# A change to a kernel

A Trainium2 kernel in Tile for eight cores. Each change is traced through the code before it is run; then its result is given, and at the end why.

## The inputs

From the reference program:

~~~python
kernel_name = 'mk_flamingo_gated_d1_seqx_r4_610644'
~~~

The reference program's inputs, by name, type and shape, before any split over the cores:

~~~text
x: bfloat16 [1, 2048, 256]
ctx_1024: bfloat16 [1, 1601, 256]
g_xattn: bfloat16 [1]
g_ffn: bfloat16 [1]
L0_xattn_Wq: bfloat16 [256, 32]
L0_xattn_bq: bfloat16 [32]
L0_xattn_Wk: bfloat16 [256, 32]
L0_xattn_bk: bfloat16 [32]
L0_xattn_Wv: bfloat16 [256, 32]
L0_xattn_bv: bfloat16 [32]
L0_xattn_Wo: bfloat16 [32, 256]
L0_xattn_bo: bfloat16 [256]
L0_ffn_router_w: bfloat16 [256, 8]
L0_ffn_router_b: bfloat16 [8]
L0_ffn_w1: bfloat16 [8, 256, 1024]
L0_ffn_b1: bfloat16 [8, 1024]
L0_ffn_w2: bfloat16 [8, 1024, 256]
L0_ffn_b2: bfloat16 [8, 256]
~~~

## The kernel

This version passes the check below.

~~~python
import concourse.bass as bass
import concourse.tile as tile
from concourse import mybir
from concourse.dve_ops import TENSOR_ADD_SAT
from concourse.masks import make_identity
from concourse.kernels.custom_comms.mesh import tile_mesh_allgather_device, tile_mesh_alltoall_device
F32 = mybir.dt.float32
BF16 = mybir.dt.bfloat16
ACTF = mybir.ActivationFunctionType
ALU = mybir.AluOpType
AX = mybir.AxisListType
ENG = mybir.EngineType
S = 2048
SK = 1601
D = 256
NT = 13
E = 8
DFF = 1024
TOPK = 512
SCALE = 1.0 / (32.0 ** 0.5)
GROUPS = [list(range(8))]
NPASS = 6
SUM_LO, SUM_HI = 1e-20, 1e20
LOCAL = 577
KW = [128, 128, 128, 128, 128, 65]
CAP = 64
YW = 258
KWJ = [128, 128, 128, 128, 65] + [128] * 8
def input_shard_spec():
    return {"x": (None, ("core_a", "core_b", "hbm"), None)}
def kernel(tc, ins, outs):
    nc = tc.nc
    out = outs[0]
    ins = {k: v[:] for k, v in ins.items()}
    x = ins["x"][0]
    ctx = ins["ctx_1024"][0]
    with tc.sbuf_pool(name="const", bufs=1) as cp, \
            tc.sbuf_pool(name="work", bufs=2) as wp, \
            tc.manual_schedule(engines={ENG.PE, ENG.Activation, ENG.DVE, ENG.SP, ENG.Pool}):
        body(tc, nc, ins, out, x, ctx, cp, wp)
def body(tc, nc, ins, out, x, ctx, cp, wp):
    with tc.psum_pool(name="ps_h", bufs=2) as ps_h, \
            tc.psum_pool(name="ps_o", bufs=1) as ps_o, \
            tc.psum_pool(name="ps_m", bufs=1) as ps_m:
        x_sb = cp.tile([128, 2, D], BF16, name="x_sb")
        c_sb = cp.tile([128, 6, D], BF16, name="c_sb")
        wqkv = cp.tile([128, 3, 2, 32], BF16, name="wqkv")
        brow = cp.tile([1, 2, 32], BF16, name="brow")
        bvb = cp.tile([128, 32], BF16, name="bvb")
        wo = cp.tile([33, D], BF16, name="wo")
        gl = cp.tile([128, 2], BF16, name="gl")
        wr_b = cp.tile([128, 2, E], BF16, name="wr_b")
        rb_b = cp.tile([128, E], BF16, name="rb_b")
        b1n = cp.tile([64, 128], BF16, name="b1n")
        b2 = cp.tile([E, D], BF16, name="b2")
        warm = cp.tile([128, 1], F32, name="warm")
        dummy = cp.tile([128, 512], BF16, name="dummy")
        idb = cp.tile([128, 128], BF16, name="idb")
        mask = cp.tile([128, 8, 128], BF16, name="mask")
        def make_mask(name, off):
            m8 = cp.tile([128, 8], BF16, name=name)
            nc.gpsimd.memset(m8[:], 1.0)
            pat = [[-32, 2], [-4, 4]]
            v = m8[:].rearrange("p (a b) -> p a b", a=2)
            nc.gpsimd.affine_select(out=v, in_=v, pattern=pat, compare_op=ALU.is_ge, fill=0.0, base=-1 - off, channel_multiplier=1)
            pat = [[32, 2], [4, 4]]
            nc.gpsimd.affine_select(out=v, in_=v, pattern=pat, compare_op=ALU.is_ge, fill=0.0, base=4 + off, channel_multiplier=-1)
            return m8
        make_identity(nc, idb[:])
        m8 = make_mask("m8", 0)
        nc.gpsimd.dma_start(out=brow[:, 0], in_=ins["L0_xattn_bq"].unsqueeze(0))
        nc.gpsimd.dma_start(out=brow[:, 1], in_=ins["L0_xattn_bk"].unsqueeze(0))
        nc.vector.memset(warm[:], 0.0)
        nc.vector.memset(dummy[:], 0.0)
        wqa = cp.tile([128, 2, 2, 4, 32], BF16, name="wqa")
        nc.vector.memset(wqa[:], 0.0)
        rows = cp.tile([128, 2, 4, 32], BF16, name="rows")
        nc.vector.memset(rows[:], 0.0)
        nc.vector.memset(rows[0:1, 1, :, 0:1], 1.0)
        qpad = cp.tile([128, 4, 32], BF16, name="qpad")
        nc.vector.memset(qpad[:], 0.0)
        ones = cp.tile([128, 128], BF16, name="ones")
        nc.vector.memset(ones[:], 1.0)
        vas = [cp.tile([128, n, 8, 5], BF16, name=f"va{i}") for i, n in enumerate((4, 1))]
        for v in vas:
            nc.vector.memset(v[:], 1.0)
        kvo = cp.tile([128, 168], BF16, name="kvo")
        nc.vector.memset(kvo[:, 128:168], 1.0)
        kvg = cp.tile([128, 8, 168], BF16, name="kvg")
        ev = cp.tile([128, 8, 2], F32, name="ev")
        tha = cp.tile([128, 8, 2], F32, name="tha")
        ya = cp.tile([128, 8, YW], BF16, name="ya")
        yc = cp.tile([128, 8, D], BF16, name="yc")
        opened = tc.collective(replica_groups=GROUPS, shared_outs=[kvg[:], ev[:], tha[:], ya[:], yc[:]], sems=6)
        cc = opened.__enter__()
        def gather(i, dst, src, pattern):
            cc.remote_dma_broadcast_einops(dst, src, remote_sem=cc.sems[i], repeat=pattern)
            cc.wait_inc(cc.sems[i], 16, acquire=[dst])
        nc.scalar.dma_start(out=wqkv[:, 0], in_=ins["L0_xattn_Wq"].rearrange("(k p) c -> p k c", p=128))
        nc.scalar.dma_start(out=wqkv[:, 1], in_=ins["L0_xattn_Wk"].rearrange("(k p) c -> p k c", p=128))
        nc.scalar.activation(warm[:], warm[:], ACTF.Exp)
        nc.sync.dma_start(out=x_sb[:, 0], in_=x[0:128])
        nc.sync.dma_start(out=c_sb[:, 0:2], in_=ctx[0:256].rearrange("(t p) d -> p t d", p=128))
        nc.sync.dma_start(out=c_sb[:, 2:4], in_=ctx[256:512].rearrange("(t p) d -> p t d", p=128))
        nc.scalar.dma_start(out=wqkv[:, 2], in_=ins["L0_xattn_Wv"].rearrange("(k p) c -> p k c", p=128))
        nc.scalar.dma_start(out=bvb[:], in_=ins["L0_xattn_bv"].partition_broadcast(128))
        pid = nc.sync.partition_id()
        nc.sync.dma_start(out=c_sb[:, 4], in_=ctx[bass.ds(pid * 128 + LOCAL, 128)])
        nc.sync.dma_start(out=c_sb[0:65, 5], in_=ctx[512:LOCAL])
        nc.sync.dma_start(out=x_sb[:, 1], in_=x[128:256])
        w1 = [cp.tile([128, 2, DFF], BF16, name=f"w1_{e}") for e in range(E)]
        w2 = [cp.tile([128, 8, D], BF16, name=f"w2_{e}") for e in range(E)]
        def load_w1(e):
            nc.sync.dma_start(out=w1[e][:], in_=ins["L0_ffn_w1"][e].rearrange("(k p) f -> p k f", p=128))
        nc.sync.dma_start(out=b1n[:], in_=ins["L0_ffn_b1"].rearrange("e (f p) -> (e f) p", p=128))
        nc.sync.dma_start(out=wo[0:32], in_=ins["L0_xattn_Wo"])
        nc.sync.dma_start(out=wo[32:33], in_=ins["L0_xattn_bo"].unsqueeze(0))
        nc.sync.dma_start(out=gl[:, 0:1], in_=ins["g_xattn"].partition_broadcast(128))
        nc.sync.dma_start(out=gl[:, 1:2], in_=ins["g_ffn"].partition_broadcast(128))
        nc.sync.dma_start(out=wr_b[:], in_=ins["L0_ffn_router_w"].rearrange("(k p) e -> p k e", p=128))
        nc.sync.dma_start(out=rb_b[:], in_=ins["L0_ffn_router_b"].partition_broadcast(128))
        nc.sync.dma_start(out=b2[:], in_=ins["L0_ffn_b2"])
        def load_weights():
            for e in range(E):
                load_w1(e)
            for e in range(E):
                nc.sync.dma_start(out=w2[e][:], in_=ins["L0_ffn_w2"][e].rearrange("(f p) d -> p f d", p=128))
        nc.vector.tensor_copy(mask[:], m8[:].unsqueeze(2).to_broadcast([128, 8, 128]))
        mhalf = cp.tile([128, 1], F32, name="mhalf")
        nc.gpsimd.memset(mhalf[:], -0.5)
        idf = cp.tile([128, 128], F32, name="idf")
        dsel = cp.tile([128, 16], BF16, name="dsel")
        dth = cp.tile([128, 16], F32, name="dth")
        thm = cp.tile([128, 1], F32, name="thm")
        dc = cp.tile([128, NPASS], F32, name="dc")
        thr = cp.tile([128, NPASS + 1], F32, name="thr")
        io16 = cp.tile([128, 16], F32, name="io16")
        mean_w = cp.tile([128, 128], BF16, name="mean_w")
        ots = [cp.tile([33, 128], BF16, name=f"ot{t}") for t in range(2)]
        cu = cp.tile([128, NPASS, 17], F32, name="cu")
        io64 = cp.tile([128, CAP], BF16, name="io64")
        tri = cp.tile([128, 128], BF16, name="tri")
        yg = cp.tile([128, YW], BF16, name="yg")
        def late_constants():
            make_identity(nc, idf[:])
            nc.gpsimd.iota(io16[:], [[1, 16]], base=1, channel_multiplier=0, allow_small_or_imprecise_dtypes=True)
            nc.gpsimd.memset(mean_w[:], 1.0 / D)
            for t in range(2):
                nc.gpsimd.memset(ots[t][32:33], 1.0)
        def gate_constants():
            for i in range(NPASS):
                nc.gpsimd.memset(cu[:, i], 17.0 ** -(i + 1))
            nc.gpsimd.iota(io64[:], [[1, CAP]], base=1, channel_multiplier=0, allow_small_or_imprecise_dtypes=True)
            nc.gpsimd.memset(tri[:], 1.0)
            nc.gpsimd.affine_select(out=tri[:], in_=tri[:], pattern=[[1, 128]], compare_op=ALU.is_ge, fill=0.0, base=0, channel_multiplier=-1)
            nc.gpsimd.memset(yg[:, D:YW], 0.0)
        def search_constants():
            with nc.allow_low_precision("0 and 1"):
                nc.vector.tensor_reduce(dsel[:], idb[:].rearrange("p (r n) -> p n r", n=16), AX.X, ALU.add)
            nc.vector.tensor_tensor(dth[:], dsel[:], io16[:], ALU.mult)
            nc.vector.tensor_reduce(thm[:], dth[:], AX.X, ALU.add)
            for i in range(NPASS):
                d = (17.0 ** -(i + 2) if i + 1 < NPASS else 0.0) - 17.0 ** -(i + 1)
                nc.vector.tensor_scalar(dc[:, i:i + 1], thm[:], d, None, ALU.mult)
            nc.vector.tensor_scalar(thr[:, 0:1], thm[:], 1.0 / 17.0, None, ALU.mult)
        def stats(src, between=None):
            st = wp.tile([128, 6], F32, name="st", tag="st")
            mv = wp.tile([128, 2], F32, name="mv", tag="mv")
            nc.vector.bn_stats(st[:], src)
            nc.vector.bn_aggr(mv[:], st[:])
            if between is not None:
                between()
            rs = wp.tile([128, 1], F32, name="rs", tag="rs")
            ve = wp.tile([128, 1], F32, name="ve", tag="ve")
            nc.vector.tensor_scalar(ve[:], mv[:, 1:2], 1e-5, None, ALU.add)
            nc.gpsimd.tensor_tensor(rs[:], ve[:], mhalf[:], ALU.pow)
            return mv, rs
        cols = cp.tile([128, 2], F32, name="cols")
        xnt = cp.tile([128, 2, 2, 128], BF16, name="xnt")
        qbd = [cp.tile([128, 8, 128], BF16, name=f"qbd{t}") for t in range(2)]
        def qnorm(t):
            mv, rs = stats(x_sb[:, t])
            xn = wp.tile([128, D], BF16, name="xn", tag="xn")
            nc.vector.tensor_scalar(xn[:], x_sb[:, t], mv[:, 0:1], rs[:, 0:1], ALU.subtract, ALU.mult)
            return xn
        def qtr(t, xn):
            pxt = ps_m.tile([128, 2, 128], BF16, name="pxt", tag="m")
            for k in range(2):
                nc.tensor.transpose(pxt[:, k], xn[:, k * 128:(k + 1) * 128], idb[:])
            nc.vector.tensor_copy(xnt[:, t], pxt[:])
        def qproj(t):
            pq = ps_m.tile([128, 128], F32, name="pq", tag="m")
            for k in range(2):
                nc.tensor.matmul(pq[:], lhsT=wqa[:, 0, k].rearrange("p g r -> p (g r)"), rhs=xnt[:, t, k], start=k == 0, stop=k == 1)
            qt = wp.tile([128, 128], BF16, name="qt", tag="qt")
            nc.vector.tensor_scalar(qt[:], pq[:], cols[:, 0:1], None, ALU.add)
            qheads(t, qt)
        def qheads(t, qt):
            for a in range(2):
                hs = slice(4 * a, 4 * a + 4)
                nc.vector.tensor_tensor(qbd[t][:, hs], qt[:].unsqueeze(1).to_broadcast([128, 4, 128]), mask[:, hs], ALU.mult)
            if t == 1:
                m2 = make_mask("m2", 64)
                nc.gpsimd.tensor_tensor(m2[:], m2[:], m8[:], ALU.add)
                nc.gpsimd.tensor_tensor(qrow[:], qt[:].unsqueeze(1).to_broadcast([128, 8, 128]), m2[:].unsqueeze(2).to_broadcast([128, 8, 128]), ALU.mult)
        qrow = cp.tile([128, 8, 128], BF16, name="qrow")
        ct = [cp.tile([128, 6, 128], BF16, name=f"ct{k}") for k in range(2)]
        kts = [cp.tile([128, n], BF16, name=f"kt{i}") for i, n in enumerate((256, 256, 65))]
        ctf = [c[:].rearrange("p t q -> p (t q)") for c in ct]
        def kv_tr(js, act=False, pair=None):
            n = len(js)
            w = sum(KW[j] for j in js)
            o = js[0] * 128
            ptrs = [ps_h.tile([128, n * 128], BF16, name="ptr", tag="h") if pair is None else pair[:, k] for k in range(2)]
            for k in range(2):
                for i, j in enumerate(js):
                    nc.tensor.transpose(ptrs[k][:, i * 128:i * 128 + KW[j]], c_sb[0:KW[j], j, k * 128:(k + 1) * 128], idb[0:KW[j], 0:KW[j]])
            for k in range(2):
                ptr = ptrs[k]
                if act and k == 1:
                    nc.scalar.copy(ctf[1][:, o:o + w], ptr[:, 0:w])
                else:
                    nc.vector.tensor_copy(ctf[k][:, o:o + w], ptr[:, 0:w])
        def kv_k(pool, tag, js, dst, act=False):
            w = sum(KW[j] for j in js)
            o = js[0] * 128
            pk = pool.tile([128, w], F32, name="pk", tag=tag)
            for k in range(2):
                nc.tensor.matmul(pk[:], lhsT=wqa[:, 1, k].rearrange("p g r -> p (g r)"), rhs=ctf[k][:, o:o + w], start=k == 0, stop=k == 1)
            if act:
                nc.scalar.activation(dst, pk[:], ACTF.Identity, bias=cols[:, 1:2])
                yield
            c = 0
            for d in dst:
                n = d.shape[-1]
                nc.vector.tensor_scalar(d, pk[:, c:c + n], cols[:, 1:2], None, ALU.add)
                c += n
                yield
        def kv_v(pool, tag, js, dst):
            n = len(js)
            w = KW[js[0]]
            pv = pool.tile([128, n, 32], F32, name="pv", tag=tag)
            for i, j in enumerate(js):
                for k in range(2):
                    nc.tensor.matmul(pv[0:w, i], lhsT=ct[k][:, j, 0:w], rhs=wqkv[:, 2, k], start=k == 0, stop=k == 1)
            nc.vector.tensor_tensor(
                dst, pv[0:w, 0:n].rearrange("p t (h d) -> p t h d", h=8),
                bvb[0:w].rearrange("p (h d) -> p h d", h=8).unsqueeze(1).to_broadcast([w, n, 8, 4]), ALU.add)
        def ktile(j):
            return kts[j // 2][:, j % 2 * 128:j % 2 * 128 + KWJ[j]] if j < 5 else kvg[:, j - 5, 0:128]
        def vtile(j, h):
            return vas[j // 4][0:KWJ[j], j % 4, h] if j < 5 else kvg[:, j - 5, 128 + 5 * h:133 + 5 * h]
        x1 = cp.tile([128, 2, D], F32, name="x1")
        xbs = [cp.tile([128, D], BF16, name=f"xb{t}") for t in range(2)]
        p_all = cp.tile([128, 2, E], F32, name="p_all")
        xtb = cp.tile([128, 2, 2, 128], BF16, name="xtb")
        tg = cp.tile([128, 2], F32, name="tg")
        wr = cp.tile([128, 2, E], F32, name="wr")
        rb = cp.tile([128, E], F32, name="rb")
        b1c = cp.tile([128, 64], F32, name="b1c")
        def scores(ps_s, t, j, mid=None):
            w = KWJ[j]
            s = ps_s.tile([128, 2, 512], F32, name="s", tag="s")
            for half in range(2):
                if half and mid is not None:
                    next(mid)
                nc.tensor.matmul(s[0:w, half], lhsT=ktile(j),
                                 rhs=qbd[t][:, 4 * half:4 * half + 4].rearrange("p h q -> p (h q)"), start=True, stop=True)
            return expo(s, w)
        def expo(s, w):
            ex = wp.tile([128, 8, 128], BF16, name="ex", tag="ex", bufs=4)
            nc.scalar.activation(ex[0:w].rearrange("p h q -> p (h q)"), s[0:w].rearrange("p a b -> p (a b)"), ACTF.Exp, scale=SCALE)
            return ex
        def scores_pair(ps_s, js):
            ss = [ps_s.tile([128, 2, 512], F32, name="s", tag="s") for _ in js]
            for i, j in enumerate(js):
                for half in range(2):
                    g = 64 * i + 32 * half
                    nc.tensor.matmul(ss[i][:, half], lhsT=ktile(j)[g:g + 32],
                                     rhs=qrow[g:g + 32, 4 * half:4 * half + 4].rearrange("p h q -> p (h q)"), start=True, stop=True)
            return [expo(s, 128) for s in ss]
        def av(o, ex, j, first, last):
            w = KWJ[j]
            for h in range(8):
                nc.tensor.matmul(o[:, h], lhsT=ex[0:w, h], rhs=vtile(j, h), start=first and h == 0,
                                 stop=last and h == 7, skip_group_check=True)
        okc = cp.tile([128, 2], F32, name="okc")
        oks = cp.tile([128, 2, 8], F32, name="oks")
        okb = cp.tile([128, 1], BF16, name="okb")
        flag = cp.tile([1, 1], mybir.dt.int32, name="flag")
        def okay_sums(t, o):
            nc.vector.tensor_scalar(oks[:, t], sums[:, t], SUM_LO, None, ALU.is_ge)
            nc.vector.scalar_tensor_tensor(oks[:, t], sums[:, t], SUM_HI, oks[:, t], ALU.is_le, ALU.mult, accum_out=okc[:, t:t + 1])
        def true_max(t):
            negm = wp.tile([128, 8], F32, name="negm", tag="negm")
            part = wp.tile([128, 4], F32, name="part", tag="part")
            for h in range(8):
                for c, keys in enumerate((kts[0][:], kts[1][:], kts[2][:], kvg[:, 0:4, 0:128], kvg[:, 4:8, 0:128])):
                    pm = ps_h.tile([128, 512], F32, name="pm", tag="h")
                    w = keys.free_size()
                    nc.tensor.matmul(pm[:, 0:w], lhsT=qbd[t][:, h], rhs=keys, start=True, stop=True)
                    d = negm[:, h:h + 1] if c == 0 else part[:, c - 1:c]
                    nc.vector.tensor_reduce(d, pm[:, 0:w], AX.X, ALU.max)
                for c in range(4):
                    nc.vector.tensor_tensor(negm[:, h:h + 1], negm[:, h:h + 1], part[:, c:c + 1], ALU.max)
            nc.vector.tensor_scalar(negm[:], negm[:], -1.0, None, ALU.mult)
            hilo = wp.tile([128, 8, 33], BF16, name="hilo", tag="hilo")
            nc.vector.memset(hilo[:], 0.0)
            nc.vector.tensor_copy(hilo[:, :, 0], negm[:])
            nc.vector.tensor_tensor(hilo[:, :, 32], negm[:], hilo[:, :, 0], ALU.subtract)
            for a in range(2):
                pr = ps_m.tile([33, 4, 128], F32, name="pr", tag="m")
                for i in range(4):
                    nc.tensor.matmul(pr[:, i], lhsT=hilo[:, 4 * a + i], rhs=idb[:], start=True, stop=True)
                d = qbd[t][0:33, 4 * a:4 * a + 4]
                nc.vector.tensor_tensor(d, d, pr[:], ALU.add)
        sums = cp.tile([128, 2, 8], F32, name="sums")
        mine = cp.tile([128, 2], F32, name="mine")
        def post(t, o, full=False):
            r = wp.tile([128, 8], F32, name="r", tag="r")
            nc.vector.tensor_copy(sums[:, t], o[:, :, 4])
            nc.vector.reciprocal(r[:], sums[:, t])
            on = wp.tile([128, 8, 4], BF16, name="on", tag="on")
            nc.vector.tensor_tensor(on[:], o[:, :, 0:4], r[:].unsqueeze(2).to_broadcast([128, 8, 4]), ALU.mult)
            yield
            pt = ps_m.tile([32, 128], BF16, name="pt", tag="m")
            nc.tensor.transpose(pt[:], on[:].rearrange("p h d -> p (h d)"), idb[:])
            nc.vector.tensor_copy(ots[t][0:32], pt[:])
            yield
            pp = ps_m.tile([128, D], F32, name="pp", tag="m")
            nc.tensor.matmul(pp[:], lhsT=ots[t][:], rhs=wo[:], start=True, stop=True)
            nc.vector.scalar_tensor_tensor(x1[:, t], pp[:], tg[:, 0:1], x_sb[:, t], ALU.mult, ALU.add)
            mv, rs = stats(x1[:, t])
            yield
            px = ps_m.tile([128, 2, 128], F32, name="px", tag="m")
            for k in range(2):
                nc.tensor.transpose(px[:, k], x1[:, t, k * 128:(k + 1) * 128], idf[:])
            xtf = wp.tile([128, 2, 128], F32, name="xtf", tag="xtf")
            nc.vector.tensor_copy(xtf[:], px[:])
            xb = xbs[t]
            nc.vector.tensor_scalar(xb[:], x1[:, t], mv[:, 0:1], rs[:, 0:1], ALU.subtract, ALU.mult)
            yield
            pl = ps_m.tile([128, E], F32, name="pl", tag="m")
            for k in range(2):
                nc.tensor.matmul(pl[:], lhsT=xtf[:, k], rhs=wr[:, k], start=k == 0, stop=k == 1)
            if t == 0:
                yield
            if t == 0 or full:
                pxb = ps_h.tile([128, 2, 128], BF16, name="pxb", tag="h")
                for k in range(2):
                    nc.tensor.transpose(pxb[:, k], xb[:, k * 128:(k + 1) * 128], idb[:])
                nc.vector.tensor_copy(xtb[:, t], pxb[:])
            if t == 0:
                yield
            lg = wp.tile([128, E], F32, name="lg", tag="lg")
            nc.vector.scalar_tensor_tensor(lg[:], pl[:], rs[:, 0:1], rb[:], ALU.mult, ALU.add)
            nm = wp.tile([128, 1], F32, name="nm", tag="nm")
            nc.vector.tensor_reduce(nm[:], lg[:], AX.X, ALU.max, negate=True)
            ss = wp.tile([128, 1], F32, name="ss", tag="ss")
            nc.scalar.activation(lg[:], lg[:], ACTF.Exp, bias=nm[:], accum_out=ss[:])
            rr = wp.tile([128, 1], F32, name="rr", tag="rr")
            nc.vector.reciprocal(rr[:], ss[:])
            nc.vector.tensor_scalar(p_all[:, t], lg[:], rr[:], None, ALU.mult)
        h1 = {}
        todo1 = [(0, g) for g in range(16)]
        cnt = [0]
        def bank(name):
            cnt[0] += 1
            if ps_y is None:
                return (ps_m if cnt[0] % 3 == 0 else ps_h).tile([128, 512], F32, name=name, tag="m" if cnt[0] % 3 == 0 else "h")
            if cnt[0] % 2:
                return ps_h.tile([128, 512], F32, name=name, tag="h")
            return ps_y.tile([128, 512], F32, name=name, tag="y")
        ps_y = None
        def mm1(eng, hbank=False, ph=None):
            if not todo1:
                return
            t, g = todo1.pop(0)
            e, fq = divmod(g, 2)
            if fq == 0:
                h1[t, e] = cp.tile([128, 8, 128], BF16, name=f"h1_{t}_{e}")
            if ph is None:
                ph = ps_h.tile([128, 512], F32, name="ph", tag="h") if hbank else bank("ph")
            mm1_group(t, g, eng, ph)
        def mm1_group(t, g, eng, ph):
            e, fq = divmod(g, 2)
            ht = h1[t, e]
            ph = ph[:].rearrange("p (a b) -> p a b", a=4)
            for i in range(4):
                f = fq * 4 + i
                for k in range(2):
                    nc.tensor.matmul(ph[:, i], lhsT=w1[e][:, k, f * 128:(f + 1) * 128], rhs=xtb[:, t, k], start=k == 0, stop=k == 1)
            b = b1c[:, g * 4:g * 4 + 4]
            if eng[0] == "v":
                nc.vector.custom_op(TENSOR_ADD_SAT, out=ht[:, fq * 4:fq * 4 + 4], in0=ph,
                                    in1=b[:].unsqueeze(2).to_broadcast([128, 4, 128]), s0=float("inf"), s1=0.0)
            else:
                for i in range(4):
                    nc.scalar.activation(ht[:, fq * 4 + i], ph[:, i], ACTF.Relu, bias=b[:, i:i + 1])
        def wcopy(i, copy=nc.vector.tensor_copy):
            for k in range(2):
                copy(wqa[:, i, k, :, 1:17].rearrange("p (a h) c -> p a h c", a=2),
                                      wqkv[:, i, k].rearrange("p (h c) -> p h c", h=2).unsqueeze(1).to_broadcast([128, 2, 2, 16]))
        def brows(i):
            nc.vector.tensor_copy(rows[0:1, i, :, 1:17].rearrange("o (a h) c -> o a h c", a=2), brow[:, i].rearrange("o (h c) -> o h c", h=2).unsqueeze(1).to_broadcast([1, 2, 2, 16]))
        with tc.psum_pool(name="ps_s", bufs=2) as ps_s:
            pd = ps_m.tile([128, 512], F32, name="pd", tag="m")
            def spin(p, n, w=512):
                for i in range(n):
                    nc.tensor.matmul(p[:, 0:w], lhsT=dummy[:, 0:128], rhs=dummy[:, 0:w], start=True, stop=True)
            spin(pd, 4)
            pxr = ps_s.tile([128, 2, 128], BF16, name="pxr", tag="s")
            for k in range(2):
                nc.tensor.transpose(pxr[:, k], x_sb[:, 0, k * 128:(k + 1) * 128], idb[:])
            xrt = cp.tile([128, 2, 128], BF16, name="xrt")
            mv, rs = stats(x_sb[:, 0], lambda: nc.vector.tensor_copy(xrt[:], pxr[:]))
            spin(pd, 1)
            pw = ps_o.tile([128, 32], F32, name="pw", tag="o")
            for k in range(2):
                nc.tensor.matmul(pw[:], lhsT=ones[:], rhs=wqkv[:, 0, k], start=k == 0, stop=k == 1)
            csb = cp.tile([128, 32], F32, name="csb")
            nc.scalar.copy(csb[:], pw[:])
            pqn = ps_m.tile([128, 32], F32, name="pqn", tag="m")
            for k in range(2):
                nc.tensor.matmul(pqn[:], lhsT=xrt[:, k], rhs=wqkv[:, 0, k], start=k == 0, stop=k == 1)
            brows(0)
            qu = cp.tile([128, 32], F32, name="qu")
            nc.vector.scalar_tensor_tensor(qu[:], csb[:], mv[:, 0:1], pqn[:], ALU.mult, ALU.subtract)
            wcopy(1, nc.scalar.copy)
            nc.vector.tensor_scalar(qpad[:, 0:2, 1:17], qu[:].rearrange("p (h c) -> p h c", h=2), rs[:, 0:1], None, ALU.mult)
            brows(1)
            kv_tr([0, 1], act=True)
            pcol = ps_o.tile([128, 2], F32, name="pcol", tag="o")
            def bcol(c):
                nc.tensor.matmul(pcol[:, c:c + 1], lhsT=rows[:, c].rearrange("o g r -> o (g r)"), rhs=ones[:, 0:1], start=True, stop=True)
                return lambda: nc.vector.tensor_copy(cols[:, c:c + 1], pcol[:, c:c + 1])
            bcol(0)()
            pd2 = ps_s.tile([128, 512], F32, name="pd2", tag="s")
            spin(pd2, 1, 320)
            pq = ps_m.tile([128, 128], BF16, name="pq", tag="m")
            nc.tensor.transpose(pq[:], qpad[:].rearrange("p g r -> p (g r)"), idb[:])
            qt = wp.tile([128, 128], BF16, name="qt", tag="qt")
            nc.vector.tensor_scalar(qt[:], pq[:], -1.0, cols[:, 0:1], ALU.mult, ALU.add)
            def k0(j):
                pk = ps_s.tile([128, 128], F32, name="pk", tag="s")
                for k in range(2):
                    nc.tensor.matmul(pk[:], lhsT=wqa[:, 1, k].rearrange("p g r -> p (g r)"), rhs=ct[k][:, j], start=k == 0, stop=k == 1)
                return lambda: nc.scalar.activation(kts[0][:, j * 128:(j + 1) * 128], pk[:], ACTF.Identity, bias=cols[:, 1:2])
            bcol(1)()
            ka = k0(0)
            kb = k0(1)
            qheads(0, qt)
            ka()
            kb()
            kv_tr([2, 3], act=True)
            seq = [(0, j) for j in range(NT)] + [(1, j) for j in (4, 0, 1, 2, 3, 5, 6, 7, 8, 9, 10, 11, 12)]
            sh = [ps_m.tile([128, 512], F32, name="sa", tag="m"), ps_s.tile([128, 512], F32, name="sb", tag="s")]
            ex0 = wp.tile([128, 8, 128], BF16, name="ex", tag="ex", bufs=4)
            for a in range(2):
                nc.tensor.matmul(sh[a][:], lhsT=ktile(0), rhs=qbd[0][:, 4 * a:4 * a + 4].rearrange("p h q -> p (h q)"), start=True, stop=True)
                nc.scalar.activation(ex0[:, 4 * a:4 * a + 4].rearrange("p h q -> p (h q)"), sh[a][:], ACTF.Exp, scale=SCALE)
            pto = ps_o.tile([128, 2, 256], BF16, name="pto", tag="o")
            kv_tr([4, 5], pair=pto)
            next(kv_k(ps_h, "h", [2, 3], [kts[1][:]]))
            exs = {0: ex0, 1: scores(ps_s, 0, 1)}
            k45 = kv_k(ps_h, "h", [4, 5], [kvo[:, 0:128], kts[2][:]])
            next(k45)
            exs[2] = scores(ps_s, 0, 2)
            kv_v(ps_o, "o", [4], kvo[:, 128:168].rearrange("p (t h d) -> p t h d", t=1, h=8)[:, :, :, 0:4])
            gather(0, kvg[:], kvo[:], "R p f -> S p R f")
            nc.vector.memset(w1[0][:, 0, 0:1], 0.0)
            load_weights()
            kv_v(ps_m, "m", [0, 1, 2, 3], vas[0][:, :, :, 0:4])
            next(k45)
            wcopy(0)
            late_constants()
            o = {}
            gen = None
            for n, (t, j) in enumerate(seq):
                first, last = n % NT == 0, n % NT == NT - 1
                if first:
                    o[t] = ps_o.tile([128, 8, 5], F32, name="o", tag="o")
                if n == 12:
                    av(o[t], exs.pop(n), j, first, last)
                    gen = post(0, o[0])
                    next(gen)
                if n == 0:
                    exs[3] = scores(ps_s, *seq[3])
                if 1 < n <= 15:
                    exs[n + 2] = scores(ps_s, *seq[n + 2], mid=gen if n >= 13 else None)
                if n == 16:
                    next(gen)
                if n in (17, 19, 21, 23):
                    exs[n + 1], exs[n + 2] = scores_pair(ps_s, [seq[n + 1][1], seq[n + 2][1]])
                if n <= 17 and n != 12:
                    av(o[t], exs.pop(n), j, first, last)
                if n in (19, 21, 23, 25):
                    for i in (n - 1, n):
                        av(o[t], exs.pop(i), seq[i][1], False, i == 25)
                if n == 2:
                    kv_v(ps_m, "m", [5], vas[1][0:65, :, :, 0:4])
                    xn1 = qnorm(1)
                if n == 5:
                    qtr(1, xn1)
                if n == 6:
                    qproj(1)
                if n == 7:
                    nc.vector.tensor_copy(wr[:], wr_b[:])
                    nc.vector.tensor_copy(rb[:], rb_b[:])
                    search_constants()
                if n == 8:
                    gate_constants()
                    pcs = ps_m.tile([128, E], F32, name="pcs", tag="m")
                    for k in range(2):
                        nc.tensor.matmul(pcs[:], lhsT=mean_w[:], rhs=wr_b[:, k], start=k == 0, stop=k == 1)
                    nc.vector.tensor_tensor(wr[:], wr[:], pcs[:].unsqueeze(1).to_broadcast([128, 2, E]), ALU.subtract)
                if n == 10:
                    pb1 = ps_m.tile([128, 64], BF16, name="pb1", tag="m")
                    nc.tensor.transpose(pb1[:], b1n[:], idb[0:64, 0:64])
                    nc.vector.tensor_copy(b1c[:], pb1[:])
                if n == 10:
                    nc.scalar.activation(tg[:], gl[:], ACTF.Tanh)
                if n in (12, 17):
                    next(gen, None)
                if n == 16:
                    okay_sums(0, o[0])
                if n == 25:
                    gen = post(1, o[1])
                    next(gen)
                if n >= 16 and n != 24:
                    mm1("v" if n < 24 else "a", hbank=n >= 24)
                if n in (19, 21, 23):
                    mm1("v")
        def spread(ev):
            evr = wp.tile([128, 2, 8, 16], F32, name="evr", tag="evr", bufs=1)
            nc.vector.tensor_copy(evr[:], ev[:].rearrange("p r t -> p t r").unsqueeze(3).to_broadcast([128, 2, 8, 16]))
            pvl = ps_m.tile([128, 2, 128], F32, name="pvl", tag="m")
            for t in range(2):
                nc.tensor.transpose(pvl[:, t], evr[:, t].rearrange("p r n -> p (r n)"), idf[:])
            return pvl
        def count(pvl, i):
            cm = wp.tile([128, 256], BF16, name="cm", tag="cm")
            cn = wp.tile([128, 1], BF16, name="cn", tag="cn")
            with nc.allow_low_precision("counts up to 256 are exact in bf16"):
                nc.vector.tensor_scalar(cm[:], pvl[:].rearrange("p a b -> p (a b)"), thr[:, i:i + 1], None, ALU.is_ge, ALU.add, accum_out=cn[:])
            nc.vector.tensor_tensor(cu[:, i, 16:17], thr[:, i:i + 1], dc[:, i:i + 1], ALU.add)
            return cn
        def narrow(pc, cn, i):
            nc.tensor.matmul(pc[:, 0:16], lhsT=cn[:].to_broadcast([128, 128]), rhs=dsel[:], start=True, stop=True)
            ok = wp.tile([128, 17], F32, name="ok", tag="ok")
            nxt = thr[:, i + 1:i + 2] if i < NPASS - 1 else mine[:, 0:1]
            nc.vector.scalar_tensor_tensor(ok[:], pc[:], float(TOPK) - 0.5, cu[:, i], ALU.is_ge, ALU.mult, accum_out=nxt)
        def counters():
            pc = ps_o.tile([128, 17], F32, name="pc", tag="o")
            nc.vector.memset(pc[:, 16:17], float(S))
            return pc
        gtb = cp.tile([128, 2, E], BF16, name="gtb")
        gtt = cp.tile([E, 2, 128], BF16, name="gtt")
        okm = cp.tile([1, 1], F32, name="okm")
        mk = cp.tile([128, 2, E], BF16, name="mk")
        def gate_mask(tha):
            nc.vector.tensor_tensor(mk[:], p_all[:], tha[:, :, 0:1].rearrange("p a b -> p (b a)").unsqueeze(1).to_broadcast([128, 2, E]), ALU.is_ge)
        def gate_values():
            nc.vector.scalar_tensor_tensor(gt[:], mk[:], tg[:, 1:2], p_all[:], ALU.mult, ALU.mult)
            nc.vector.tensor_copy(gtb[:], gt[:])
        def gate_rows(pool, tag, copy):
            pg = pool.tile([E, 2, 128], BF16, name="pg", tag=tag)
            for t in range(2):
                nc.tensor.transpose(pg[:, t], gtb[:, t], idb[:])
            copy(gtt[:], pg[:])
        gt = cp.tile([128, 2, E], F32, name="gt")
        y = cp.tile([128, 2, D], BF16, name="y")
        ov = out[0].rearrange("(r t p) d -> t p r d", p=128, t=2)
        def redo():
            for t in range(2):
                true_max(t)
                o2 = ps_o.tile([128, 8, 5], F32, name="o2", tag="o")
                for j in range(NT):
                    w = KWJ[j]
                    ex = wp.tile([128, 8, 128], BF16, name="ex", tag="ex", bufs=4)
                    for a in range(2):
                        sh = ps_h.tile([128, 512], F32, name="sh", tag="h")
                        nc.tensor.matmul(sh[0:w], lhsT=ktile(j), rhs=qbd[t][:, 4 * a:4 * a + 4].rearrange("p h q -> p (h q)"), start=True, stop=True)
                        nc.scalar.activation(ex[0:w, 4 * a:4 * a + 4].rearrange("p h q -> p (h q)"), sh[0:w], ACTF.Exp, scale=SCALE)
                    av(o2, ex, j, j == 0, j == NT - 1)
                for _ in post(t, o2, full=True):
                    pass
            for e in range(E):
                h1[1, e] = cp.tile([128, 8, 128], BF16, name=f"h1_1_{e}")
            for t in range(2):
                for g in range(16):
                    mm1_group(t, g, "a", ps_h.tile([128, 512], F32, name="ph", tag="h"))
            ev2 = cp.tile([128, 8, 2], F32, name="ev2")
            tile_mesh_alltoall_device(tc, ev2[:], p_all[:], "R p t S -> S p R t", replica_groups=GROUPS)
            pvl = spread(ev2)
            pc = counters()
            for i in range(NPASS):
                narrow(pc, count(pvl, i), i)
            tha2 = cp.tile([128, 8, 2], F32, name="tha2")
            tile_mesh_allgather_device(tc, tha2[:], mine[:], "R p f -> S p R f", replica_groups=GROUPS)
            gate_mask(tha2)
            gate_values()
            gate_rows(ps_m, "m", nc.vector.tensor_copy)
            pb = ps_m.tile([128, 2, D], F32, name="pb", tag="m")
            for t in range(2):
                nc.tensor.matmul(pb[:, t], lhsT=gtt[:, t], rhs=b2[:], start=True, stop=True)
            nc.vector.tensor_tensor(x1[:], x1[:], pb[:], ALU.add)
            for t in range(2):
                for e in range(E):
                    py = ps_h.tile([128, 512], F32, name="py", tag="h")
                    for f in range(8):
                        nc.tensor.matmul(py[:, 0:D], lhsT=h1[t, e][:, f], rhs=w2[e][:, f], start=f == 0, stop=f == 7)
                    dst = y[:, t] if e == E - 1 else x1[:, t]
                    nc.vector.scalar_tensor_tensor(dst, py[:, 0:D], gt[:, t, e:e + 1], x1[:, t], ALU.mult, ALU.add)
                yr = cp.tile([128, 8, D], BF16, name=f"yr{t}")
                tile_mesh_allgather_device(tc, yr[:], y[:, t], "R p d -> S p R d", replica_groups=GROUPS)
                nc.sync.dma_start(out=ov[t], in_=yr[:])
        with tc.psum_pool(name="ps_y", bufs=4, reuse_waits="tile") as ps_y:
            def mm2(t, e):
                py = ps_y.tile([128, 2, D], F32, name="py", tag="y")
                for i in range(2):
                    for f in range(8):
                        nc.tensor.matmul(py[:, i], lhsT=h1[t, e + i][:, f], rhs=w2[e + i][:, f], start=f == 0, stop=f == 7)
                        if i == 1 and f == 7:
                            nc.scalar.copy(eoa[:, e:e + 2], py[:])
                        if f % 4 == 3:
                            yield
            eoa = cp.tile([128, E, D], BF16, name="eoa")
            def quanta():
                for e in (0, 2, 4, 6):
                    yield from mm2(0, e)
            work2 = quanta()
            turn = [0]
            def fill():
                turn[0] ^= 1
                if turn[0] and todo1:
                    mm1("a", hbank=True)
                else:
                    next(work2, None)
            for k in range(5):
                if k:
                    next(gen, None)
                for _ in range((0, 0, 2, 1, 1)[k]):
                    fill()
            cc.remote_dma_broadcast_einops(ev[:], p_all[:], remote_sem=cc.sems[1], rearrange="R p t S -> S p R t")
            cc.wait_inc(cc.sems[1], 16, acquire=[ev[:]])
            okay_sums(1, o[1])
            nc.vector.tensor_tensor(okb[:], okc[:, 0:1], okc[:, 1:2], ALU.add)
            for _ in range(3):
                fill()
            pvl = spread(ev)
            pc = counters()
            for i in range(NPASS):
                cn = count(pvl, i)
                fill()
                if i == NPASS - 1:
                    pf = ps_m.tile([128, 1], F32, name="pf", tag="m")
                    nc.tensor.matmul(pf[:], lhsT=ones[:], rhs=okb[:], start=True, stop=True)
                    nc.vector.tensor_copy(mine[:, 1:2], pf[:])
                narrow(pc, cn, i)
                if i < 5:
                    fill()
            gather(2, tha[:], mine[:], "R p f -> S p R f")
            while todo1:
                mm1("a", hbank=True)
            for _ in work2:
                pass
            gate_mask(tha)
            pn = ps_m.tile([128, 2, E], F32, name="pn", tag="m")
            nc.tensor.matmul(pn[:, 0], lhsT=tri[:], rhs=mk[:, 1], start=True, stop=True)
            nc.tensor.matmul(pn[:, 1], lhsT=ones[:], rhs=mk[:, 1], start=True, stop=True)
            gate_values()
            gate_rows(ps_h, "h", nc.scalar.copy)
            pb = ps_y.tile([128, D], F32, name="pb", tag="y")
            pcb = ps_y.tile([128, D], F32, name="pcb", tag="y")
            slot = cp.tile([128, E], F32, name="slot")
            nc.vector.tensor_tensor(slot[:], pn[:, 0], mk[:, 1], ALU.mult)
            sel = cp.tile([128, E, CAP], BF16, name="sel")
            selg = cp.tile([128, E, CAP], BF16, name="selg")
            sgt = cp.tile([128, 4, 128], BF16, name="sgt")
            xtc = cp.tile([128, 2, E, CAP], BF16, name="xtc")
            eo = cp.tile([128, 4, D], BF16, name="eo")
            h1c = [cp.tile([128, 8, CAP], BF16, name=f"h1c{e}") for e in range(E)]
            groups = (0, 1), (1, 4), (4, 8)
            yb = [cp.tile([128, 128], BF16, name=f"yb{c}") for c in range(2)]
            acc = cp.tile([128, 4, D], F32, name="acc")
            def gate_a(e):
                nc.vector.scalar_tensor_tensor(x1[:, 0], eoa[:, e], gt[:, 0, e:e + 1], x1[:, 0], ALU.mult, ALU.add)
            nc.gpsimd.tensor_tensor(acc[:], eoa[:, 4:8], gt[:, 0, 4:8].unsqueeze(2).to_broadcast([128, 4, D]), ALU.mult)
            for e in range(E):
                nc.vector.tensor_scalar(sel[:, e], io64[:], slot[:, e:e + 1], None, ALU.is_equal)
                if e == 1:
                    nc.vector.tensor_reduce(yg[:, D:D + 1], pn[:, 1], AX.X, ALU.max)
            def pack(gi):
                e0, e1 = groups[gi]
                px = (ps_o if gi % 2 == 0 else ps_m).tile([128, 512], F32, name="pxc", tag="om"[gi % 2])
                n = (e1 - e0) * CAP
                pxs = [px[:, 0:n], px[:, 256:256 + n]]
                for k in range(2):
                    nc.tensor.matmul(pxs[k], lhsT=xbs[1][:, k * 128:(k + 1) * 128],
                                     rhs=sel[:, e0:e1].rearrange("p a b -> p (a b)"), start=True, stop=True)
                for k in range(2):
                    nc.scalar.copy(xtc[:, k, e0:e1].rearrange("p a b -> p (a b)"), pxs[k])
            pack(0)
            nc.tensor.matmul(pb[:], lhsT=gtt[:, 0], rhs=b2[:], start=True, stop=True)
            nc.tensor.matmul(pcb[:], lhsT=gtt[:, 1], rhs=b2[:], start=True, stop=False, skip_group_check=True)
            pack(1)
            nc.gpsimd.tensor_tensor(selg[:], sel[:], gtb[:, 1].unsqueeze(2).to_broadcast([128, E, CAP]), ALU.mult)
            nc.gpsimd.tensor_tensor(acc[:, 0:2], acc[:, 0:2], acc[:, 2:4], ALU.add)
            nc.gpsimd.tensor_tensor(acc[:, 0], acc[:, 0], acc[:, 1], ALU.add)
            def up(e):
                pool, tag = {2: (ps_m, "m"), 3: (ps_o, "o"), 6: (ps_y, "y"), 7: (ps_y, "y")}.get(e, (ps_h, "h"))
                ph = pool.tile([128, 8, CAP], F32, name="phc", tag=tag)
                for f in range(8):
                    for k in range(2):
                        nc.tensor.matmul(ph[:, f], lhsT=w1[e][:, k, f * 128:(f + 1) * 128], rhs=xtc[:, k, e], start=k == 0, stop=k == 1)
                b = b1c[:, e * 8:e * 8 + 8]
                if e in (3, 6):
                    for f in range(8):
                        nc.scalar.activation(h1c[e][:, f], ph[:, f], ACTF.Relu, bias=b[:, f:f + 1])
                    return
                nc.vector.custom_op(TENSOR_ADD_SAT, out=h1c[e][:], in0=ph[:], in1=b.unsqueeze(2).to_broadcast([128, 8, CAP]), s0=float("inf"), s1=0.0)
            def down(p, pool, tag, cols=((0, D),)):
                for c0, c1 in cols:
                    py = pool.tile([128, 512], F32, name="pyc", tag=tag)
                    for f in range(8):
                        for i in range(2):
                            nc.tensor.matmul(py[64 * i:64 * i + 64, c0:c1], lhsT=h1c[2 * p + i][:, f], rhs=w2[2 * p + i][:, f, c0:c1],
                                             start=f == 0, stop=f == 7, skip_group_check=True)
                    nc.scalar.copy(eo[:, p, c0:c1], py[:, c0:c1])
                    yield
            for e in range(2):
                gate_a(e)
            up(0)
            pack(2)
            up(1)
            for e in range(2, 4):
                gate_a(e)
            up(2)
            nc.vector.tensor_tensor(x1[:, 0], x1[:, 0], pb[:], ALU.add)
            nc.vector.tensor_tensor(yg[:, 0:D], x1[:, 0], acc[:, 0], ALU.add)
            gather(3, ya[:], yg[:], "R p d -> S p R d")
            nc.sync.dma_start(out=ov[0], in_=ya[:, :, 0:D])
            for e in range(3, 8):
                up(e)
            pst = ps_m.tile([128, 4, 128], BF16, name="pst", tag="m")
            for p in range(4):
                nc.tensor.transpose(pst[:, p], selg[:, 2 * p:2 * p + 2].rearrange("p a b -> p (a b)"), idb[:])
            nc.vector.tensor_copy(sgt[:], pst[:])
            next(down(0, ps_o, "o"))
            next(down(1, ps_h, "h"))
            next(down(2, ps_h, "h"))
            c2 = ((0, 128), (128, 256))
            for _ in down(3, ps_y, "y", c2):
                pass
            for p in range(3):
                nc.tensor.matmul(pcb[:], lhsT=sgt[:, p], rhs=eo[:, p], start=False, stop=False, skip_group_check=True)
            for i, (c0, c1) in enumerate(c2):
                nc.tensor.matmul(pcb[:, c0:c1], lhsT=sgt[:, 3], rhs=eo[:, 3, c0:c1], start=False, stop=True, skip_group_check=True)
                nc.vector.tensor_tensor(yb[i][:], x1[:, 1, c0:c1], pcb[:, c0:c1], ALU.add)
                gather(4 + i, yc[:, :, c0:c1], yb[i][:], "R p d -> S p R d")
            nc.vector.tensor_reduce(okm[:], tha[0:1, :, 1], AX.X, ALU.min)
            over = cp.tile([1, 1], F32, name="over")
            nc.vector.tensor_reduce(over[:], ya[0:1, :, D], AX.X, ALU.max)
            nc.vector.scalar_tensor_tensor(flag[:], over[:], CAP + 0.5, okm[:], ALU.is_le, ALU.mult)
            opened.__exit__(None, None, None)
            okay = nc.values_load(flag[:], min_val=0, max_val=2048)
            nc.sync.dma_start(out=ov[1], in_=yc[:])
            with tc.If(okay != 2048, preferred_fallthrough_block=False):
                redo()
~~~

## The check

Each version is built for the chip and then run in the instruction-level simulator with its race detector on. The run must end, and the outputs must be finite and agree with the reference within bounds. A version can fail by a data race, a semaphore race, a deadlock, NaN or inf, wrong values, a read of memory that it has not written, or a refusal by the build. The simulator fills memory that was never written with NaN and refuses most reads of bytes that still belong to an earlier tile. Tile gives a tile its slot at its first write; tiles of one tag take their slots in the order in which the code first writes them, while other ready work may be reordered; a deadlock over slots is found when the kernel is built.

## Change 1, to the kernel above

~~~diff
--- before.py
+++ after.py
@@ -658,18 +658,17 @@
                     nc.tensor.matmul(pf[:], lhsT=ones[:], rhs=okb[:], start=True, stop=True)
                     nc.vector.tensor_copy(mine[:, 1:2], pf[:])
                 narrow(pc, cn, i)
-                if i < 5:
+                if i < 2:
                     fill()
             gather(2, tha[:], mine[:], "R p f -> S p R f")
-            while todo1:
-                mm1("a", hbank=True)
-            for _ in work2:
-                pass
+            assert not todo1
+            fill()
             gate_mask(tha)
             pn = ps_m.tile([128, 2, E], F32, name="pn", tag="m")
             nc.tensor.matmul(pn[:, 0], lhsT=tri[:], rhs=mk[:, 1], start=True, stop=True)
             nc.tensor.matmul(pn[:, 1], lhsT=ones[:], rhs=mk[:, 1], start=True, stop=True)
             gate_values()
+            fill()
             gate_rows(ps_h, "h", nc.scalar.copy)
             pb = ps_y.tile([128, D], F32, name="pb", tag="y")
             pcb = ps_y.tile([128, D], F32, name="pcb", tag="y")
@@ -686,7 +685,7 @@
             acc = cp.tile([128, 4, D], F32, name="acc")
             def gate_a(e):
                 nc.vector.scalar_tensor_tensor(x1[:, 0], eoa[:, e], gt[:, 0, e:e + 1], x1[:, 0], ALU.mult, ALU.add)
-            nc.gpsimd.tensor_tensor(acc[:], eoa[:, 4:8], gt[:, 0, 4:8].unsqueeze(2).to_broadcast([128, 4, D]), ALU.mult)
+            nc.gpsimd.tensor_tensor(acc[:], eoa[:, 0:4], gt[:, 0, 0:4].unsqueeze(2).to_broadcast([128, 4, D]), ALU.mult)
             for e in range(E):
                 nc.vector.tensor_scalar(sel[:, e], io64[:], slot[:, e:e + 1], None, ALU.is_equal)
                 if e == 1:
@@ -702,6 +701,8 @@
                 for k in range(2):
                     nc.scalar.copy(xtc[:, k, e0:e1].rearrange("p a b -> p (a b)"), pxs[k])
             pack(0)
+            for _ in work2:
+                pass
             nc.tensor.matmul(pb[:], lhsT=gtt[:, 0], rhs=b2[:], start=True, stop=True)
             nc.tensor.matmul(pcb[:], lhsT=gtt[:, 1], rhs=b2[:], start=True, stop=False, skip_group_check=True)
             pack(1)
@@ -729,12 +730,12 @@
                                              start=f == 0, stop=f == 7, skip_group_check=True)
                     nc.scalar.copy(eo[:, p, c0:c1], py[:, c0:c1])
                     yield
-            for e in range(2):
+            for e in range(4, 6):
                 gate_a(e)
             up(0)
             pack(2)
             up(1)
-            for e in range(2, 4):
+            for e in range(6, 8):
                 gate_a(e)
             up(2)
             nc.vector.tensor_tensor(x1[:, 0], x1[:, 0], pb[:], ALU.add)
~~~

### Trace

1. The diff, hunk by hunk.
 - Search loop: the second `fill()` runs for i < 2 instead of i < 5, which moves quanta of `work2` (PE matmuls into tag "y", ACT copies into `eoa`).
 - After `gather(2, ...)`: the two drains become `assert not todo1` and one `fill()`. Another `fill()` lands between `gate_values()` and `gate_rows`.
 - The GpSimd product into `acc` reads `eoa[:, 0:4]` and `gt[:, 0, 0:4]` instead of 4:8.
 - `for _ in work2: pass` now stands after `pack(0)`, before the `pb` and `pcb` matmuls.
 - `gate_a` runs for 4, 5 and then 6, 7 instead of 0, 1 and then 2, 3.

2. Does the assert hold? `todo1` starts with 16 entries. In the main loop `if n >= 16 and n != 24` fires for 16..23 and 25, which is 9 calls. `if n in (19, 21, 23)` adds 3, so 12 are popped and 4 are left (g = 12..15, experts 6 and 7).
 The fills before the search are 0+0+2+1+1 = 4, then 3 more: 7 in all. `turn[0] ^= 1` makes fills 1, 3, 5 and 7 odd, so each calls `mm1`. Four pops empty the list at fill 7, before the search begins. The assert is true at build time, and the removed `while todo1` loop had no trips to make.

3. How far has `work2` got at each place? `mm2` yields at f = 3 and f = 7 for both values of i, so 4 steps per pair and 16 steps for the pairs 0, 2, 4, 6. Fills 2, 4 and 6 take steps 1..3. The search now gives two fills for i = 0 and 1, and one each for i = 2..5: 8 fills, and with `todo1` empty each is a `work2` step. That makes 11.
 The fill before `gate_mask` is step 12: i = 1, f = 4..7 of pair 4, and `nc.scalar.copy(eoa[:, e:e + 2], py[:])` precedes that yield. So experts 0..5 are in `eoa` by then. The fill after `gate_values` is step 13, the first four matmuls of pair 6. The drain after `pack(0)` takes steps 14..16, with the copy into `eoa[:, 6:8]`, and ends the generator.

4. Is any `eoa` slice read before its write in program order? The `acc` product reads 0:4, copied at steps 4 and 8, both inside the search. `gate_a(4)` and `gate_a(5)` read slices copied at step 12. `gate_a(6)` and `gate_a(7)` stand after `up(1)`, later than the drain at step 16. Had `acc` kept 4:8 it would have read 6:8 before the drain; the hunk that swaps it to 0:4 is what prevents that. Tile then makes the RAW waits from ACT to GpSimd and to DVE, since `eoa` is an ordinary tile.

5. Is every expert counted exactly once? `acc` holds experts 0..3; `acc[:, 0:2] += acc[:, 2:4]` and then `acc[:, 0] += acc[:, 1]` fold four slices. `x1[:, 0]` takes 4, 5, 6, 7 through `gate_a` and then `pb`. `yg[:, 0:D]` adds `acc[:, 0]`. All eight appear once with matching `gt` columns. The order of fp32 adds changes, which is a rounding effect only; `acc` is F32 and the result is stored as bf16.

6. Tag "y" has 4 bufs of one bank ([128, 2, 256] F32 = 2048 bytes). First writes: py0, py2, py4, py6, then pb, pcb, phc(6), phc(7), pyc. `pb = ps_y.tile(...)` comes before the rest of pair 6 is emitted, but a slot is taken at the first write, and py6 was first written at step 13, before the `pb` matmul. The order is therefore that of the earlier version. pb follows py0 and pcb follows py2, both released by ACT copies at steps 4 and 8. phc(6) follows py4, copied at step 12, and phc(7) follows py6, copied at step 16. pyc follows pb, released by the DVE add into `x1` before `gather(3`.

7. Can the engines now wait in a circle? In program order PE runs step 12, the `pn` pair, step 13, the `gate_rows` transposes, the `pack(0)` matmuls, steps 14..16, then pb.
 ACT runs copy 4:6, the gtt copy, two xtc copies, copy 6:8. DVE runs mask, gate values, slot, sel and the reduce into `yg[:, D:D + 1]`, none of which waits on pair 6. `pack(0)` needs `sel` from DVE and the "o" slot last held by `pc`, read by the last `narrow`. Pair 6 needs only `h1`, `w2` and a slot that no earlier "y" tile holds. Each wait points to earlier code, so no cycle forms. For the "h" slot of `pg`, the earlier users are the mm1 tiles, evacuated by ACT Relu before these copies.

8. Does the open group of py6 get harmed? After step 13 its i = 0 group is half done while transposes and `pack(0)` write elsewhere. By the Trainium skill's PSUM page, `first_mm` clears bits only over the bank holding its output, on the quadrants written. pg is in `ps_h` and px in `ps_o`, so the bits of py6's bank stay. The i = 1 start clears the bits of the i = 0 columns, but not their data, and that group stopped at f = 7, so nothing is added there again. The ACT copy reads py6 after the last matmul, through Tile's dependency.

9. Are the inputs of pair 6 ready? `h1[0, 6]` and `h1[0, 7]` come from g = 12..15 at fills 1, 3, 5 and 7; step 13 is fill 17. `w2[6]` and `w2[7]` are loaded by `load_weights`, with tracked writes.

10. Do the remote operations shift? `gather(2`, `gather(3` and the later ones keep their order and semaphores; none was touched. The `pn` tile in `ps_m` is still read by `slot` and the reduce before `pack(1)` takes that slot. No wait on `tha` goes away, since `gate_mask(tha)` stays after the gather.

11. `redo` writes its own `h1`, `x1` and `gt` uses and never reads `eoa` or `acc`, so the moved drain does not touch it.

12. Nothing found fails. The riskiest new access is the read of `eoa[:, 6:8]` by `gate_a(6)` and `gate_a(7)`, now that its writer is late; `for _ in work2: pass` after `pack(0)` closes it, standing ahead of both. The forecast is that the version passes.

Verdict before the run: it passes the check (chance of passing: 95 in 100).

### Result

The version passed the check.

## Why change 1 passed

A near version read memory that it had not written, or went out of bounds:

~~~text
concourse.bass_interp.WorkerFailure: Worker process crashed during simulation: 1 (exit code 1), 2 (exit code 1), 3 (exit code 1), 4 (exit code 1), 5 (exit code 1), 6 (exit code 1), 7 (exit code 1), 8 (exit code 1)
Worker 1 raised RuntimeError: Attempt to read data for sbuf tensor eoa_963 (id: 156) accessed memory that's partially uninitialized
(The other workers' errors are in this exception's `raised`, and on stderr.)
~~~

From that version to this one:

~~~diff
--- before.py
+++ after.py
@@ -686,5 +686,5 @@
             def gate_a(e):
                 nc.vector.scalar_tensor_tensor(x1[:, 0], eoa[:, e], gt[:, 0, e:e + 1], x1[:, 0], ALU.mult, ALU.add)
-            nc.gpsimd.tensor_tensor(acc[:], eoa[:, 4:8], gt[:, 0, 4:8].unsqueeze(2).to_broadcast([128, 4, D]), ALU.mult)
+            nc.gpsimd.tensor_tensor(acc[:], eoa[:, 0:4], gt[:, 0, 0:4].unsqueeze(2).to_broadcast([128, 4, D]), ALU.mult)
             for e in range(E):
                 nc.vector.tensor_scalar(sel[:, e], io64[:], slot[:, e:e + 1], None, ALU.is_equal)
@@ -731,10 +731,10 @@
                     nc.scalar.copy(eo[:, p, c0:c1], py[:, c0:c1])
                     yield
-            for e in range(2):
+            for e in range(4, 6):
                 gate_a(e)
             up(0)
             pack(2)
             up(1)
-            for e in range(2, 4):
+            for e in range(6, 8):
                 gate_a(e)
             up(2)
~~~

`work2` has 16 steps, four per expert pair, and each pair's `nc.scalar.copy(eoa[:, e:e + 2], py[:])` comes before that pair's fourth yield. Fills 2, 4 and 6 take steps 1 to 3. The search adds 6 + 2 = 8, and the fills around `gate_mask` and `gate_values` add two, so 13 steps are done when the `acc` product is written. At that point `eoa` holds experts 0 to 5. Experts 6 and 7 come at step 16, in `for _ in work2:` after `pack(0)`.

The easiest place to break is therefore the GpSimd product, which stands before that drain. Hunk 1 makes it read `eoa[:, 0:4]`, copied at steps 4 and 8. The near version read `eoa[:, 4:8]`, half of it unwritten there, and the message names `eoa_963` as "partially uninitialized". The message prints no instruction; that this product is the reader follows from the code, since it is the only `eoa` read there that precedes the copy of 6:8, and the near version's `gate_a` reads only experts 0 to 3, copied at steps 4 and 8.

Hunk 2 is the counterpart: `gate_a` takes 4 to 7, with 6 and 7 after the drain, so each expert counts once. Hunk 1 without it was not run.

The deciding rule is the check's: memory must be written before it is read. Tile orders a read behind writes already traced; a copy that the code issues later cannot feed it.

On a chip. No chip run of this version is shown, and a pass in the simulator leaves that open.

The trace in hindsight. The forecast was right. Step 4 decided it, on the count in step 3: 3 + 8 + 1 = 12 steps before `gate_mask`, 13 before the `acc` product, and the copy of experts 6 and 7 at step 16. It also said that `acc` on 4:8 "would have read 6:8 before the drain", which is what the near version's message shows. Step 6 is short by one tile: `down(3, ps_y, "y", c2)` makes a `pyc` tile for each of its two column ranges, so tag "y" has ten tiles and not nine. The second `pyc` cannot wait for the slot of `pcb`, whose last matmul needs the `eo` columns copied from that `pyc`; the slots of phc(6) and phc(7), read out earlier, are there for it. The change does not touch those lines, so the verdict stands. The pass settles the doubts over the assert (16 - 12 - 4 = 0 groups left), over the order of tag "y" and a slot deadlock in steps 6 and 7, and over py6's half-done group in step 8, in the simulator. No step rested on left-out lines.

To carry over. When a generator that fills a buffer is drained later, count its yields up to each read of that buffer and compare the slice read with the slices already copied; when a slice is swapped between two accumulators, check that each expert is still added once.
